# A change to a kernel

A Trainium2 kernel in raw Bass. Each change is traced through the code before it is run; then its result is given, and at the end why.

## The inputs

From the reference program:

~~~python
kernel_name = 'mk_gnn_resnorm_d4_gnn_r32_69cb88'
~~~

The reference program's inputs, by name, type and shape:

~~~text
x: float32 [3125, 128]
src: int32 [103125]
dst: int32 [103125]
edge_weight: float32 [103125]
L0_gnn_weight: float32 [128, 128]
L0_gnn_b: float32 [128]
L1_gnn_W: float32 [128, 128]
L1_gnn_att_src: float32 [4, 32]
L1_gnn_att_dst: float32 [4, 32]
L1_gnn_gat_bias: float32 [128]
L1_gnn_skip_W: float32 [128, 128]
L1_gnn_skip_b: float32 [128]
L1_gnn_ln_g: float32 [128]
L1_gnn_ln_b: float32 [128]
L2_gnn_Wq: float32 [128, 128]
L2_gnn_Wk: float32 [128, 128]
L2_gnn_Wv: float32 [128, 128]
L2_gnn_Wo: float32 [128, 128]
L3_gnn_w1_l: float32 [128, 256]
L3_gnn_w1_r: float32 [128, 256]
L3_gnn_b1: float32 [256]
L3_gnn_w2_l: float32 [256, 128]
L3_gnn_w2_r: float32 [256, 128]
L3_gnn_b2: float32 [128]
~~~

## The kernel

This version passes the check below. Parts that the changes do not touch are left out, as marked.

~~~python
from contextlib import ExitStack
import concourse.bass as bass
from concourse import mybir
F32 = mybir.dt.float32
BF16 = mybir.dt.bfloat16
I32 = mybir.dt.int32
I16 = mybir.dt.int16
ALU = mybir.AluOpType
ACT = mybir.ActivationFunctionType
AX_X = mybir.AxisListType.X
P = 128
N = 3125
D = 128
E = 103125
NT = -(-N // P)
NP = NT * P
REST = N - (NT - 1) * P
BANK = 512
CW = 400
NCW = NP // CW
HALF = NP // 2
HB = NCW // 2
UN = 5
HEADS = 4
PAIR = 64
C = D // HEADS
# ... lines 27 to 36 left out
LAPS = 4 * (NP // (4 * WD * LW))
# ... lines 38 to 43 left out
UNROLL = 4
EARLY = 2
# ... lines 46 to 51 left out
FULL_NODES = (NT - 1) * (C + 1)
# ... lines 53 to 106 left out
def edge_tables(nc, k):
    with ExitStack() as ctx:
# ... lines 109 to 113 left out
        BW = BT * P
# ... lines 115 to 145 left out
        end = sb("end", [P, WT])
        crowd = sb("crowd", [P, WT])
        first = sb("first", [P, WT])
        more = sb("more", [P, WT])
        past = sb("past", [P, WT])
        before = sb("before", [P, WT])
        nought = sb("nought", [P, 2 * (NP - ROWS) * NP // P])
        ps = ctx.enter_context(nc.psum_tensor("ps_tab", [P, 8, BANK], F32))
# ... lines 154 to 169 left out
        def _(sp):
# ... lines 171 to 184 left out
            sp.dma_start(k.X[0:REST, NT - 1, :], k.x[(NT - 1) * P:N, :]).then_inc(x_in, 16)
# ... lines 186 to 242 left out
        def _(dve):
# ... lines 244 to 269 left out
            def place(b):
# ... lines 271 to 285 left out
            def unpack_near(b):
                cols = slice(b * BW, (b + 1) * BW)
# ... lines 288 to 308 left out
            dve.wait_ge(summed, 1)
# ... lines 310 to 313 left out
        def _(pe):
# ... lines 315 to 348 left out
            pe.matmul(ps[:, 1, 16:16 + WT - 1], wrap[:], start[:, 1:WT], start=False, stop=True,
                      skip_group_check=True).then_inc(shifted, 1)
# ... lines 351 to 356 left out
            for q in range(1, WT):
                last = pe.matmul(ps[:, 1, 32 + q:32 + WT], ones[:], more[:, 0:WT - q], start=False, stop=True,
                                 skip_group_check=True)
            last.then_inc(summed, 1)
# ... lines 361 to 364 left out
        def _(act):
# ... lines 366 to 373 left out
            act.activation(pair[:, :, :, 1], ew[:], ACT.Copy).then_inc(ew_ready, 1)
            for v, column in ((0, k.col_ids), (1, k.col_weight)):
                act.wait_ge(cols_turned, v + 1)
                act.activation(column[:, 0:4 * P], ps[:, 2 + 2 * v, :], ACT.Copy).then_inc(cols_taken, 1)
                act.activation(column[:, 4 * P:ECOL], ps[:, 3 + 2 * v, 0:ECOL - 4 * P], ACT.Copy).then_inc(cols_taken, 1)
# ... lines 379 to 382 left out
            for b in range(BATCHES):
                cols = slice(b * BW, (b + 1) * BW)
# ... lines 385 to 389 left out
                act.activation(weight[:, cols], ps[:, 7, 0:BW], ACT.Copy).then_inc(taken, 1)
                act.wait_ge(turned, 2 * b + 2)
                act.activation(ids[:, cols], ps[:, 6, 0:BW], ACT.Copy).then_inc(taken, 1)
            flat_out(2, k.before)
def build_matrices(nc, k):
    with ExitStack() as ctx:
# ... lines 396 to 406 left out
        ps = ctx.enter_context(nc.psum_tensor("bm_ps", [P, 8, BANK], F32))
# ... lines 408 to 420 left out
        PIECES = (LAPS // UNROLL - 1) // EARLY
# ... lines 422 to 430 left out
        def each_crowded(eng, work, prepare=None, conclude=None):
# ... lines 432 to 489 left out
        def _(pe):
            pe.sem_inc(used, RING)
            pe.sem_inc(copied, 4)
            def products(lap, u, nth):
                def place(i, plane):
# ... lines 495 to 521 left out
        def _(act):
# ... lines 523 to 527 left out
            def copy_out(lap, u, nth):
                act.wait_ge(used, lap + (RING + 1))
                for h in range(2):
                    bank = BANKS * u + HALF_BANKS * h
                    act.wait_ge(stored[u][h], nth * 16 + 16)
                    act.activation(stage[:, u, HALF_LW * h:HALF_LW * (h + 1)].rearrange("p (b w) v c -> p b (w v c)", b=HALF_BANKS),
                                   ps[0:KEYS, bank:bank + HALF_BANKS, 0:PER_BANK * WIDE], ACT.Copy).then_inc(copied, 1)
# ... lines 535 to 547 left out
            def reload_early():
                for t in range(EARLY):
                    act.wait_ge(k.early_in[t], PIECES * 16)
# ... lines 551 to 558 left out
        def _(sp):
# ... lines 560 to 565 left out
            def load_early(t, n):
                sp.dma_start(k.pair[:, t, bass.ds(n * PIECE, PIECE)].rearrange("p (t h l) -> p t h l", t=1, l=SL),
                             k.weight_rs[:, t:t + 1, bass.ds(n * (HI // PIECES), HI // PIECES)]).then_inc(k.early_in[t], 16)
            with sp.Fori(0, 1) as some:
                four_laps(store, some)
            for t in range(EARLY):
                with sp.Fori(1 + t * PIECES, 1 + (t + 1) * PIECES) as some:
                    four_laps(store, some)
                    load_early(t, some - (1 + t * PIECES))
# ... lines 575 to 577 left out
def tile_columns(t, width=D, per_bank=4):
    return t // per_bank, (t % per_bank) * width
def flat(ps, columns=NP):
# ... lines 581 to 583 left out
def hold(eng, sem, value, held):
    eng.wait_ge(sem, value)
    eng.sem_inc(held, 1)
class Chain:
    def __init__(self, eng, sem):
        self.eng, self.sem, self.n = eng, sem, 0
    def step(self, ins):
        self.n += 1
        ins.then_inc(self.sem, 1)
        self.eng.wait_ge(self.sem, self.n)
# ... lines 594 to 601 left out
def gcn_gat_rows(nc, k, heads, cols, e, count):
    with ExitStack() as ctx:
# ... lines 604 to 607 left out
        TWO = 2
        WIDE = TWO * P
        SUPERS = -(-NT // TWO)
        LAST = SUPERS - 1
        RINGS = 6
# ... lines 613 to 618 stand in the diff
        GROUPS = ((0, 12), (12, 20), (20, 25))
        PLACES = (((0, 0, 3), (1, 3, 3), (2, 6, 3), (3, 9, 3)), ((4, 12, 3), (5, 15, 3), (6, 18, 2)),
                  ((7, 20, 3), (3, 23, 2)))
        TURNED = ((0, 12), (12, 25))
# ... lines 623 to 639 left out
        att = e_flat[:, UN * D:(UN + 2) * D].rearrange("p (s h c) -> p s h c", s=2, c=C)
        mixed = e_flat[:, (UN + 2) * D:(UN + 4) * D].rearrange("p (s h c) -> p s h c", s=2, c=C)
# ... lines 642 to 654 left out
        node = sb("gr_node", [P, TWO, TWO * (C + 1)])
        ps = ctx.enter_context(nc.psum_tensor("gr_ps", [P, 8, BANK], F32))
# ... lines 657 to 664 left out
        (set_up, looped, masked, bests, small, ranged, turned, raised, weighed, summed, drained, joined, kept, turned_n,
# ... lines 666 to 670 left out
        node_stored = [sem(f"gr_node_stored{i}") for i in range(TWO)]
# ... lines 672 to 674 left out
        both = k.ident[0:ROWS, :].rearrange("p (q c) -> p q c", c=PAIR)[:, :, 0:C + 1]
        def need(eng, what, value):
            if not isinstance(value, int) or value > 0:
                eng.wait_ge(what, value)
        def is_super(g, which):
            return isinstance(g, int) and g == which
        def width(g):
            return 1 if is_super(g, LAST) else TWO
        def slot(g, h):
            return h % TWO if is_super(g, LAST) else 0
        def places(g, h):
            first = slot(g, h) * P
            return slice(first, first + (REST if is_super(g, LAST) else WIDE))
        def rows(g):
# ... lines 689 to 700 stand in the diff
            if h < TWO:
                return g, h + TWO
            return (None if is_super(g, LAST) else g + 1), h - TWO
        def counts_done(g):
            return g * 5 + (2 * width(g) + 1)
        @block.sync
        def _(sp):
            def load(g, j):
                load_rows(sp, count[:, j, :], k.count_rs, g * TWO + j).then_inc(loaded[j], 16)
            def store_node(g, h):
                n = TWO * (C + 1)
                hold(sp, kept, g * HEADS + (h + 1), held_sp)
                sp.dma_start(k.node_d[:, h, bass.ds(g * (TWO * (C + 1)), n)], node[:, h % TWO, 0:n]
                             ).then_inc(node_stored[h % TWO], 16)
            def super_tile(g):
                if not is_super(g, 0):
                    store_node(g - 1, HEADS - 1)
                if is_super(g, LAST):
                    for i in range(TWO):
                        sp.wait_ge(node_stored[i], LAST * TWO * 16)
                    sp.dma_start(count[:, 1, 0:HEADS * FULL_NODES].rearrange("p (h c) -> p h c", h=HEADS), k.node_d
                                 ).then_inc(nodes_in, 16)
                hold(sp, turned_n, counts_done(g), held_sp)
                hold(sp, masked, g * TWO + width(g), held_sp)
                if not is_super(g, LAST):
                    for j in range(width(g + 1)):
                        load(g + 1, j)
                hold(sp, taken_n, counts_done(g), held_sp)
                w = width(g) * P
                sp.dma_start(counts_out[:, :, bass.ds(g * WIDE, w)], count_t[:, :, 0:w]).then_inc(stored, 16)
                if not is_super(g, LAST):
                    for h in range(HEADS - 1):
                        store_node(g, h)
# ... lines 734 to 740 left out
            load(0, 0)
            load(0, 1)
            sp.dma_start(k.skip_w[:], k.L1_gnn_skip_W).then_inc(next_in, 16)
            for n, v in enumerate((k.L1_gnn_gat_bias, k.L1_gnn_skip_b, k.L1_gnn_ln_g, k.L1_gnn_ln_b)):
# ... lines 745 to 751 stand in the diff
        def _(pool):
            pool.memset(big[:], BIG).then_inc(set_up, 1)
# ... lines 754 to 759 stand in the diff
                    pool.wait_ge(gcn_used, t + (1 - UN))
                    pool.tensor_copy(left[:, u, :].unsqueeze(1), k.X[:, bass.ds(t, 1), :]).then_inc(gcn_left, 1)
            def super_tile(g):
                for j in range(width(g)):
                    pool.wait_ge(loaded[j], g * 16 + 16)
                    own = count[:, j, bass.ds((g * TWO + j) * P, P)]
                    pool.tensor_tensor(own, own, k.ident[:], ALU.add).then_inc(looped, 1)
            super_tile(0)
# ... lines 768 to 770 left out
            with pool.Fori(TWO, LAST - 1) as g:
                super_tile(g)
            super_tile(LAST - 1)
            super_tile(LAST)
        @block.tensor
        def _(pe):
            def gcn_sums():
                def add_tile(u, tile):
                    for b in range(NCW):
                        last = pe.matmul(ps[:, b, 0:CW], left[:, u, :], tile[:, b * CW:(b + 1) * CW],
                                         start=False, stop=True, skip_group_check=True)
# ... lines 782 to 811 left out
            def mix(n):
# ... lines 813 to 815 left out
                        pe.wait_ge(heads_out, 1)
                    for i in range(tiles):
                        last = pe.matmul(ps[:, b, i * WIDTH:(i + 1) * WIDTH], XT[:, (first + i) * P:(first + i + 1) * P],
                                         mixing[:], start=True, stop=True)
# ... lines 820 to 839 stand in the diff
                first, blocks = ((0, CUT), (CUT, CUT), (2 * CUT, 1))[part]
                for j in range(width(g)):
                    for s in range(blocks):
                        bank = 0 if part == 2 else 3 * j + s // 4
# ... lines 844 to 850 left out
            def first_counts(g):
                pe.wait_ge(looped, g * TWO + width(g))
                need(pe, raised, g * (HEADS * PIECES))
                turn_counts(g, 0)
            def other_counts(g):
                pe.wait_ge(raised, g * (HEADS * PIECES) + PIECES)
                turn_counts(g, 1)
            def last_counts(g):
                pe.wait_ge(taken_n, g * 5 + (width(g) + 1))
                turn_counts(g, 2)
            def gather(g, h, s):
                for j in range(width(g)):
                    c = (slot(g, h) + j) * P
                    last = pe.matmul(ps[j * PAIR:j * PAIR + C + 1, 7, 0:rows(g)], heads[:, h, s, :], e[:, s, c:c + rows(g)],
                                     start=s == 0, stop=s == NT - 1, skip_group_check=True)
                return last
            def gather_first(g, h):
                u = g * HEADS + h
                pe.wait_ge(weighed, u * 2 + 1)
                need(pe, drained, u)
                for s in range(CUT):
                    gather(g, h, s)
            def gather_chunk(g, h, i):
                if i == RINGS:
                    pe.wait_ge(weighed, (g * HEADS + h) * 2 + 2)
                for s in range(i * BLOCKS, min(NT, (i + 1) * BLOCKS)):
                    last = gather(g, h, s)
                if i == PIECES - 1:
                    last.then_inc(summed, 1)
            def join(g, h):
                u = g * HEADS + h
                pe.wait_ge(drained, u + 1)
                need(pe, kept, u)
                pe.matmul(ps[:, 6, 0:TWO * (C + 1)], out_t[0:ROWS, :], both, start=True, stop=True
                          ).then_inc(joined, 1)
            def super_tile(g):
                for h in range(HEADS):
                    g0, h0 = (g, h - 1) if h else (g - 1, HEADS - 1)
                    before = h > 0 or not is_super(g, 0)
                    for i in range(RINGS):
                        turn_piece(g, h, i)
                    for i in range(RINGS, PIECES):
# ... lines 893 to 899 stand in the diff
                    if before:
                        join(g0, h0)
# ... lines 902 to 907 stand in the diff
                else:
                    pe.wait_ge(rows_kept, rows_parts(h - 1) + n + 1)
                first, end = GROUPS[n]
                for t in range(first, end, PER_BANK):
# ... lines 912 to 924 left out
            def turn_rows(h, half):
                for t in range(*TURNED[half]):
                    b, c = tile_columns(t)
                    last = pe.transpose(ps[:, b, c:c + P], cols[:, h, t:t + 1].to_broadcast([P, P]), k.ident[:])
# ... lines 929 to 964 left out
            turn_rows(2, 1)
            pe.wait_ge(rows_kept, rows_parts(2) + 1)
            turn_rows(3, 0)
            pe.wait_ge(rows_kept, rows_parts(3))
# ... lines 969 to 980 stand in the diff
                act.wait_ge(looped, g * TWO + (j + 1))
                need(act, bests, g * (2 * HEADS) - (1 - j))
                act.activation(closed[:, j], count[:, j], ACT.Relu, scale=-BIG, bias=big[:]).then_inc(masked, 1)
            def power(g, h, i):
                act.wait_ge(turned, (g * HEADS + h) * PIECES + (i + 1))
# ... lines 986 to 992 stand in the diff
                    need(act, stored, g * 16)
                    need(act, weighed, g * (2 * HEADS) - 1)
                else:
                    need(act, weighed, g * (2 * HEADS))
                w = width(g)
                for j in range(w if part < 2 else 1):
                    act.wait_ge(turned_n, g * 5 + (part * w + j + 1))
                    if part < 2:
                        act.activation(count_t[:, part * CUT:(part + 1) * CUT, j * P:(j + 1) * P],
                                       ps[:, 3 * j:3 * j + 3, :].rearrange("p b (s c) -> p (b s) c", c=P), ACT.Copy
                                       ).then_inc(taken_n, 1)
                    else:
                        act.activation(count_t[:, 2 * CUT, 0:w * P], ps[:, 0, 0:w * P], ACT.Copy).then_inc(taken_n, 1)
            def drain(g, h):
# ... lines 1007 to 1020 stand in the diff
                    before = h > 0 or not is_super(g, 0)
                    for i in range(PIECES):
                        power(g, h, i)
                    if before:
                        drain(g0, h0)
# ... lines 1026 to 1038 stand in the diff
                act.activation(src_rows[:, h, cut], flat(ps)[:, cut], ACT.Copy).then_inc(rows_kept, 1)
            def take_early(j):
                act.wait_ge(turned_n, j + 1)
                for bank, banks, s in EARLY_BANKS[j]:
                    last = act.activation(count_t[:, s:s + banks * PER_BANK, j * P:(j + 1) * P],
                                          ps[:, bank:bank + banks, :].rearrange("p b (s c) -> p (b s) c", c=P), ACT.Copy)
                last.then_inc(taken_n, 1)
            def keep_turned(h, half):
                cut = slice(TURNED[half][0] * P, TURNED[half][1] * P)
                act.wait_ge(rows_made, rows_parts(h) + half + 1)
                act.activation(src_rows[:, h, cut], flat(ps)[:, cut], ACT.Copy, scale=4.0).then_inc(rows_kept, 1)
            def take_sums(piece):
                cut = slice(2 * piece * CW, 2 * (piece + 1) * CW)
                act.activation(agg[:, cut].rearrange("p (b c) -> p b c", c=CW), ps[:, 2 * piece:2 * piece + 2, 0:CW],
                               ACT.Copy).then_inc(sums_by_act, 1)
            def deviate(n):
                tiles = slice(*GROUPS[n])
                act.wait_ge(var_ready, n + 1)
                act.activation(norm.root[:, tiles], norm.var[:, tiles], ACT.Sqrt, scale=1.0 / D, bias=eps[:]
                               ).then_inc(root_ready, 1)
            def take_x(n):
                first, end = GROUPS[n]
                act.wait_ge(x_turned, n + 1)
                act.activation(XT[:, first * P:end * P], flat(ps)[:, first * P:end * P], ACT.Copy).then_inc(xt_out, 1)
            def take_heads(n):
                act.wait_ge(headed, n + 1)
                for b, first, tiles in PLACES[n]:
                    own = slice(first, first + tiles)
                    mixed = ps[:, b, 0:tiles * WIDTH].rearrange("p (s w) -> p s w", w=WIDTH)
                    act.activation(heads[:, :, own, 0:C].rearrange("p h s c -> p s h c"),
                                   mixed[:, :, 0:D].rearrange("p s (h c) -> p s h c", c=C), ACT.Copy)
                    last = act.activation(cols[:, :, own].rearrange("p k s -> p s k"), mixed[:, :, D:WIDTH], ACT.Copy)
                last.then_inc(heads_out, 1)
            act.dma_start(gcn_w[:], k.L0_gnn_weight).then_inc(weights_in, 16)
            act.dma_start(gcn_bias[:], k.L0_gnn_b.rearrange("(p a) -> p a", a=1)).then_inc(weights_in, 16)
            act.dma_start(mixing[:, 0:D], k.L1_gnn_W).then_inc(weights_in, 16)
# ... lines 1075 to 1081 stand in the diff
            act.activation(out_t[:, 0:1], eps[:], ACT.Sqrt)
            act.wait_ge(gcn_used, NT)
            take_sums(0)
            take_sums(2)
            for b in range(NCW):
                act.wait_ge(layered, b + 1)
                act.activation(HT[:, b * CW:(b + 1) * CW], ps[:, b, 0:CW], ACT.Relu, bias=gcn_bias[:]).then_inc(rectified, 1)
            mask(0, 0)
            deviate(0)
            take_early(0)
            mask(0, 1)
# ... lines 1093 to 1103 left out
            for n in range(len(GROUPS)):
                take_heads(n)
            for h in range(BY_PRODUCT, HEADS):
                for half in range(2):
                    keep_turned(h, half)
# ... lines 1109 to 1117 stand in the diff
                cut = slice(2 * piece * CW, 2 * (piece + 1) * CW)
                dve.tensor_copy(agg[:, cut].rearrange("p (b c) -> p b c", c=CW), ps[:, 2 * piece:2 * piece + 2, 0:CW]
                                ).then_inc(sums_by_dve, 1)
            def add_x(n):
                first, end = GROUPS[n]
                dve.wait_ge(turned_h, -(-end // PER_BANK))
                steps.step(dve.tensor_tensor(T[:, first:end], tiles_of(ps)[:, first:end], k.X[:, first:end], ALU.add))
            def measure(n):
                first, end = GROUPS[n]
                own = slice(first, end)
# ... lines 1128 to 1136 left out
            def scale(n):
                first, end = GROUPS[n]
                own = slice(first, end)
# ... lines 1140 to 1147 left out
            def best(g, h, j):
                if is_super(g, 0):
                    hold(dve, rows_kept, rows_parts(h + 1), held)
                hold(dve, masked, g * TWO + (j + 1), held)
                done = g * (2 * HEADS) + (width(g) * h + j)
                if not isinstance(done, int) or done:
                    hold(dve, bests, done, held)
                n = columns(g)
                dve.tensor_tensor_reduce(out=unread[:, 0:n], in0=src_rows[:, h, 0:n],
                                         in1=closed[:, j, 0:n], scale=1.0, scalar=FLOOR, op0=ALU.subtract, op1=ALU.max,
                                         accum_out=best_u[:, h % TWO, j:j + 1]).then_inc(bests, 1)
            def level(g, pair):
                w = width(g)
                hs = slice(TWO * pair, TWO * pair + TWO)
                at = bass.ds(g * TWO, w)
                minus_d = cols[:, HEADS + TWO * pair:HEADS + TWO * pair + TWO, at]
                shifts = cols[:, 2 * HEADS:4 * HEADS, at].rearrange("p (k h) s -> p k h s", k=2)[:, :, hs]
                bound = under[:, :, 0:w]
                done = (g * TWO + pair) * 2
# ... lines 1167 to 1170 left out
                dve.wait_ge(small, done + 1)
                dve.scalar_tensor_tensor(bound, bound, 0.2, bound, ALU.mult, ALU.min).then_inc(small, 1)
                dve.wait_ge(small, done + 2)
                dve.tensor_tensor(bounds_u[:, :, hs, 0:w], bound.unsqueeze(1).to_broadcast([P, 2, TWO, w]), shifts, ALU.add
                                  ).then_inc(levelled, 1)
            def slot_free(g, h):
                return 1 if is_super(g, LAST) and h else 0
            def span(g, h):
                u = g * HEADS + h
                need(dve, turned, (u - slot_free(g, h)) * PIECES)
                dve.wait_ge(levelled, g * TWO + (h // TWO + 1))
                n = columns(g)
                for j in range(width(g)):
                    last = dve.tensor_scalar(r[:, slot(g, h) + j, 0:n], src_rows[:, h, 0:n], bounds_u[:, 1, h, j:j + 1],
                                             bounds_u[:, 0, h, j:j + 1], ALU.add, ALU.max)
                last.then_inc(ranged, 1)
            def weigh(g, h, first, last):
                part = e[:, first:last, places(g, h)]
                dve.scalar_tensor_tensor(part, part, 1.0, count_t[:, first:last, places(g, 0)], ALU.min, ALU.mult
                                         ).then_inc(weighed, 1)
            def weigh_first(g, h):
                dve.wait_ge(raised, (g * HEADS + h) * PIECES + RINGS)
                if h == 0:
                    dve.wait_ge(taken_n, g * 5 + width(g))
                weigh(g, h, 0, CUT)
            def weigh_rest(g, h):
                dve.wait_ge(raised, (g * HEADS + h) * PIECES + PIECES)
                if h == 0:
                    dve.wait_ge(taken_n, counts_done(g))
                weigh(g, h, CUT, NT)
            def add_own(g):
                for j in range(TWO):
                    dve.wait_ge(loaded[j], g * 16 + 16)
                    own = count[:, j, (g * TWO + j) * P:(g * TWO + j + 1) * P]
                    dve.tensor_tensor(own, own, k.ident[:], ALU.add).then_inc(looped, 1)
            def first_super():
                for h in range(TWO):
                    for j in range(TWO):
                        best(0, h, j)
                level(0, 0)
                span(0, 0)
                best(0, 2, 0)
                best(0, 2, 1)
# ... lines 1214 to 1230 stand in the diff
                best(1, 1, 1)
                level(1, 0)
            def super_tile(g):
                for h in range(HEADS):
                    span(g, h)
                    if h:
                        weigh_rest(g, h - 1)
                    else:
                        weigh_rest(g - 1, HEADS - 1)
                    g2, h2 = next_best(g, h)
                    best(g2, h2, 0)
                    if not h % TWO:
                        weigh_first(g, h)
                    if width(g2) > 1:
                        best(g2, h2, 1)
                    if h % TWO:
                        weigh_first(g, h)
                        level(g2, h2 // TWO)
            steps = Chain(dve, normed)
            dve.wait_ge(weights_in, 5 * 16)
            for s in range(2):
                last = dve.tensor_tensor(mixed[:, s], mixing[:, 0:D].rearrange("p (h c) -> p h c", c=C), att[:, s], ALU.mult
# ... lines 1253 to 1274 left out
            with dve.Fori(1, LAST - 1) as g:
                super_tile(g)
            super_tile(LAST - 1)
            span(LAST, 0)
            weigh_rest(LAST - 1, HEADS - 1)
            best(LAST, 2, 0)
            span(LAST, 1)
# ... lines 1282 to 1301 stand in the diff
            return ctx.enter_context(nc.sbuf_tensor(name, shape, dt))
        def sem(name):
            return ctx.enter_context(nc.semaphore(name))
        RING = 4
        PIECES = ((4, 0, 4), (5, 4, 4), (6, 8, 4), (4, 12, 4), (5, 16, 4), (6, 20, 4), (4, 24, 1))
        NPIECE = len(PIECES)
        FREE_AT = (0, 0, 0, 1, 2, 3, 4)
        LAPS = NT // RING - 1
# ... lines 1310 to 1342 left out
        node = ring[3][:, 0:HEADS * FULL_NODES].rearrange("p (h t c) -> p h t c", h=HEADS, c=C + 1)
        ps = ctx.enter_context(nc.psum_tensor("ar_ps", [P, 8, BANK], F32))
        loaded = [sem(f"ar_loaded{u}") for u in range(RING)]
        (big_set, left_ready, masked, scored, bounds, bounded, raised, weighed, turned, taken, summed, kept,
# ... lines 1347 to 1359 left out
        def each_tile_of(eng, step, first=0):
# ... lines 1361 to 1368 left out
        def _(sp):
# ... lines 1370 to 1377 left out
            with sp.Fori(0, LAPS) as lap:
                for u in range(RING):
                    t = lap * RING + u
                    sp.wait_ge(weighed, t * 2 + (2 * RING + 2))
                    load(t + RING, u)
            for t in range(LAPS * RING, NT - RING):
                sp.wait_ge(weighed, t * 2 + (2 * RING + 2))
                load(t + RING, t % RING)
            load_sources(sp, k, ring[0], 0).then_inc(ring_in[0], 16)
            for u in range(1, UN):
                sp.wait_ge(weighed, (NT - UN + u) * 2 + (2 * RING + 2))
# ... lines 1389 to 1410 left out
        def _(pe):
# ... lines 1412 to 1442 left out
            def score(t, u, s):
                pe.wait_ge(left_ready, t + 1)
                pe.wait_ge(bounds, t * 2 + (s + 2))
                for b in range(HB):
                    cols = slice(s * HALF + b * CW, s * HALF + (b + 1) * CW)
                    last = pe.matmul(ps[:, b, 0:CW], left[:, u % RING, :], k.XT[:, cols], start=True, stop=True)
                last.then_inc(scored, 1)
            def turn_piece(t, u, i):
                bank, first, n = PIECES[i]
                halves = 1 if (first + n) * P <= HALF else 2
                pe.wait_ge(weighed, t * 2 + (2 * RING + halves))
                pe.wait_ge(taken, t * NPIECE + (NPIECE + FREE_AT[i]))
                for j in range(n):
                    last = pe.transpose(ps[:, bank, j * P:(j + 1) * P],
                                        p[:, u % 2, (first + j) * P:(first + j + 1) * P], k.ident[:])
                last.then_inc(turned, 1)
            def gather(t, i):
                bank, first, n = PIECES[i]
                pe.wait_ge(taken, t * NPIECE + (NPIECE + i + 1))
                if i == 0:
                    pe.wait_ge(kept, t + 1)
# ... lines 1464 to 1466 left out
                if i == NPIECE - 1:
                    last.then_inc(summed, 1)
# ... lines 1469 to 1510 left out
            pe.wait_ge(kept, NT + 1)
# ... lines 1512 to 1525 left out
        def _(act):
            act.sem_inc(taken, NPIECE)
            def mask(t, u, lap):
                act.wait_ge(loaded[u], lap * 16 + 16)
                if not isinstance(t, int) or t > 1:
                    act.wait_ge(bounds, t * 2 + 1)
                act.activation(closed[:, u % 2], counts[u], ACT.Relu, scale=-BIG, bias=big[:]).then_inc(masked, 1)
            def raise_halves(t, u):
                act.wait_ge(bounded, t + 1)
                for s in range(2):
                    half = p[:, u % 2, s * HALF:(s + 1) * HALF]
                    act.activation(half, half, ACT.Exp, scale=-1.0, bias=low[:, u % 2]).then_inc(raised, 1)
            def take(t, i):
                bank, first, n = PIECES[i]
                act.wait_ge(turned, t * NPIECE + (2 * NPIECE + i + 1))
                act.activation(pt[:, i, 0:n * P], ps[:, bank, 0:n * P], ACT.Copy).then_inc(taken, 1)
# ... lines 1542 to 1550 left out
            def take_turned(n, turned_by, out, before=0):
                first, end = (ENDS if before else GROUPS)[n]
                act.wait_ge(turned_by, before + n + 1)
                act.activation(k.XT[:, first * P:end * P], flat(ps)[:, first * P:end * P], ACT.Copy).then_inc(out, 1)
# ... lines 1555 to 1559 left out
            def normalise_tiles(layer, n, first, end, dst, ready):
                act.wait_ge(mean_ready, layer * len(GROUPS) + n + 1)
                for t in range(first, end):
                    last = act.activation(dst[:, t], T[:, t], ACT.Identity, scale=norm.root[:, t:t + 1],
                                          bias=norm.mean[:, t:t + 1])
                last.then_inc(ready, 1)
            def take_query(b):
                act.wait_ge(query_made, b + 1)
                act.activation(QN[:, b * CW:(b + 1) * CW], ps[:, CHUNK_BANK[b], 0:CW], ACT.Copy).then_inc(query_out, 1)
            def take_values(j):
                first, end = j * PER_BANK, min(NT, (j + 1) * PER_BANK)
                act.wait_ge(values_made, j + 1)
                act.activation(values[:, first:end].rearrange("p t d -> p (t d)"), ps[:, 4 + j % 4, 0:(end - first) * D],
                               ACT.Copy).then_inc(values_out, 1)
# ... lines 1574 to 1576 left out
            act.activation(turned_w[:].rearrange("p n d -> p (n d)"), ps[:, 7, 0:3 * D], ACT.Copy).then_inc(w_out, 1)
# ... lines 1578 to 1581 left out
            act.activation(joint[:, 1], ps[:, 7, D:2 * D], ACT.Copy, scale=0.5).then_inc(joint_out, 1)
# ... lines 1583 to 1603 left out
            act.activation(norm.root[:], norm.var[:], ACT.Sqrt, scale=1.0 / D, bias=eps[:, 1:2]).then_inc(root_ready, 1)
            act.wait_ge(mean_ready, 2 * NG + 1)
            for first, end in ((SHARE, ENDS[1][1]), ENDS[2]):
                for t in range(first, end):
                    last = act.activation(k.X[:, t], mixed[:, t], ACT.Identity, scale=norm.root[:, t:t + 1],
                                          bias=norm.mean[:, t:t + 1])
# ... lines 1610 to 1613 left out
        def _(dve):
            dve.sem_inc(bounds, 2)
            dve.sem_inc(weighed, 2 * RING)
            dve.sem_inc(kept, 1)
# ... lines 1618 to 1694 left out
            def weigh(t, u, s):
                dve.wait_ge(raised, t * 2 + (s + 1))
                half = slice(s * HALF, (s + 1) * HALF)
                dve.tensor_tensor_reduce(out=p[:, u % 2, half], in0=p[:, u % 2, half], in1=counts[u % RING][:, half],
                                         scale=1.0, scalar=0.0, op0=ALU.mult, op1=ALU.add,
                                         accum_out=z_u[:, u % 2, s:s + 1]).then_inc(weighed, 1)
            def keep(t, u):
                dve.wait_ge(weighed, t * 2 + (2 * RING + 2))
                dve.tensor_scalar(z[:, 0:1], z_u[:, u % 2, 0:1], z_u[:, u % 2, 1:2], 1e-30, ALU.add, ALU.max
                                  ).then_inc(mixed_step, 1)
                dve.wait_ge(mixed_step, t * 3 + 1)
                dve.reciprocal(z[:, 1:2], z[:, 0:1]).then_inc(mixed_step, 1)
                dve.wait_ge(mixed_step, t * 3 + 2)
                dve.wait_ge(summed, t + 1)
                own = mixed[:, bass.ds(t, 1), :]
                dve.scalar_tensor_tensor(own, ps[:, 7, 0:D].unsqueeze(1), z[:, 1:2], k.X[:, bass.ds(t, 1), :], ALU.mult,
                                         ALU.add).then_inc(kept, 1)
                dve.wait_ge(kept, t + 2)
                dve.bn_stats(norm.s6[:, bass.ds(t, 1), :].rearrange("p t c -> p (t c)"),
                             own.rearrange("p t d -> p (t d)")).then_inc(mixed_step, 1)
# ... lines 1715 to 1785 left out
def sage_rows(nc, k, ring, ring_in, left, parts, counts_head):
    with ExitStack() as ctx:
# ... lines 1788 to 1791 left out
        LAPS = NT // UN
# ... lines 1793 to 1814 left out
        ps = ctx.enter_context(nc.psum_tensor("sage_ps", [P, 8, BANK], F32))
# ... lines 1816 to 1827 left out
        def last_bank(t):
            return min(NCW - 1, ((t + 1) * P - 1) // CW)
        def wait_sums(eng, n, b):
            if b < NCW - 1:
                eng.wait_ge(bank_summed, n * (NCW - 1) + b + 1)
            else:
                eng.wait_ge(used, UN + (n + 1) * NT)
        @block.sync
        def _(sp):
# ... lines 1837 to 1847 left out
            for n in (0, 2, 1):
# ... lines 1849 to 1853 left out
                if full < end:
                    sp.dma_start(k.out[(NT - 1) * P:N, :], T[0:REST, NT - 1, :]).then_inc(stored, 16)
# ... lines 1856 to 1886 left out
        def _(pe):
            pe.sem_inc(used, UN)
            def sums(n, u, left_parts, right, opens=False, signals=False):
                for b in range(NCW):
                    if opens and n:
                        pe.wait_ge(own_out, b + 1)
                    for i, part in enumerate(left_parts):
                        last = pe.matmul(ps[:, b, 0:CW], part, right[:, columns(b)], start=opens and i == 0, stop=True,
                                         skip_group_check=True)
# ... lines 1896 to 1916 left out
            def layers():
# ... lines 1918 to 1927 left out
                for j in range(YB):
                    for t in range(j * PER_BANK, min(NT, (j + 1) * PER_BANK)):
                        pe.wait_ge(hid, NCW + last_bank(t) + 1)
# ... lines 1931 to 1940 left out
            def finish():
                for j in range(YB):
                    for t in range(j * PER_BANK, min(NT, (j + 1) * PER_BANK)):
                        pe.wait_ge(gated, last_bank(t) + 1)
                        c = t % PER_BANK * D
                        pe.matmul(ps[:, j, c:c + D], gate[:, t * P:(t + 1) * P], k.ident[:], start=True, stop=True)
                        last = pe.matmul(ps[:, j, c:c + D], k.ident[:], k.X[:, t, :], start=False, stop=True,
                                         skip_group_check=True)
# ... lines 1949 to 1960 left out
        def _(dve):
# ... lines 1962 to 2006 left out
            def add_own(b):
                dve.wait_ge(meant, b + 1)
                dve.tensor_tensor(gate[:, columns(b)], gate[:, columns(b)], own_t[:, columns(b)], ALU.add
                                  ).then_inc(z_ready, 1)
# ... lines 2011 to 2054 left out
        def _(act):
# ... lines 2056 to 2064 left out
            for h in range(2):
                for b in range(NCW):
                    act.wait_ge(made, h * NCW + b + 1)
                    act.activation(hidden[:, h, columns(b)], ps[:, b, 0:CW], ACT.Relu, bias=b1[:, h:h + 1]).then_inc(hid, 1)
            for b in range(NCW):
                act.wait_ge(own_made, b + 1)
                act.activation(own_t[:, columns(b)], ps[:, b, 0:CW], ACT.Identity, bias=b2[:]).then_inc(own_out, 1)
# ... lines 2072 to 2082 left out
            def write_rows(n, first, end):
                act.wait_ge(mean_ready, n + 1)
                for t in range(first, end):
                    last = act.activation(T[:, t], tiles_of(ps)[:, t], ACT.Identity, scale=norm.root[:, t:t + 1],
                                          bias=norm.mean[:, t:t + 1])
# ... lines 2088 to 2103 left out
def program(nc, ins, out):
# ... lines 2105 to 2117 left out
    with ExitStack() as ctx:
# ... lines 2119 to 2149 left out
        k.last_node = sb("last_node", [P, HEADS, C + 1])
        with (nc.sbuf_tensor("heads", [P, HEADS, NT, C + 1], F32) as heads,
              nc.sbuf_tensor("att_cols", [P, 4 * HEADS, NT], F32) as cols,
              nc.sbuf_tensor("exponentials", [P, NT, 2 * P], F32) as e):
# ... lines 2154 to 2183 left out
~~~

## The check

Each version is built for the chip and then run in the instruction-level simulator with its race detector on. The run must end, and the outputs must be finite and agree with the reference within bounds. A version can fail by a data race, a semaphore race, a deadlock, NaN or inf, wrong values, a read of memory that it has not written, or a refusal by the build. The simulator fills memory that was never written with NaN and refuses most reads of bytes that still belong to an earlier tile.

## Change 1, to the kernel above

~~~diff
--- before.py
+++ after.py
@@ -613,6 +613,7 @@
         BLOCKS = 2
         PIECES = -(-NT // BLOCKS)
         CUT = RINGS * BLOCKS
+        PER_PIECE = -(-NT // (PIECES - RINGS))
         ROWS = PAIR + C + 1
         FLOOR = -1.0e29
         WIDTH = D + 4 * HEADS
@@ -689,12 +690,16 @@
             return REST if is_super(g, LAST) else P
         def columns(g):
             return NP if is_super(g, LAST) else N
-        def each_super(eng, work):
+        def each_super(eng, work, last):
             work(0)
             with eng.Fori(1, LAST - 1) as g:
                 work(g)
             work(LAST - 1)
-            work(LAST)
+            last()
+        def ring_bank(g, h, i):
+            return (h * PIECES + i if is_super(g, LAST) else i) % RINGS
+        def last_bank(h):
+            return 7 - h % TWO
         def rows_parts(h):
             return 3 * min(h, BY_PRODUCT) + 2 * max(h - BY_PRODUCT, 0)
         def next_best(g, h):
@@ -745,7 +750,7 @@
                 sp.dma_start(k.vecs[:, n], v.partition_broadcast(P)).then_inc(next_in, 16)
             for n, v in enumerate((k.L2_gnn_Wq, k.L2_gnn_Wk, k.L2_gnn_Wv, k.L2_gnn_Wo)):
                 sp.dma_start(k.wjoin[:, n], v).then_inc(next_in, 16)
-            each_super(sp, super_tile)
+            each_super(sp, super_tile, lambda: super_tile(LAST))
             sp.wait_ge(stored, SUPERS * 16)
             sp.wait_ge(nodes_in, 16)
         @block.gpsimd
@@ -754,6 +759,7 @@
             pool.memset(eps[:], EPS_LN).then_inc(set_up, 1)
             pool.tensor_copy(left, k.X[:, 0:UN, :]).then_inc(gcn_left, 1)
             pool.memset(heads[:], 1.0).then_inc(set_up, 1)
+            pool.memset(k.last_node[:], 1.0).then_inc(set_up, 1)
             with pool.Fori(1, NT // UN) as lap:
                 for u in range(UN):
                     t = lap * UN + u
@@ -820,20 +826,22 @@
                 last.then_inc(headed, 1)
             def turn_piece(g, h, i):
                 u = g * HEADS + h
+                chained = is_super(g, LAST) and h > 0
                 if i == 0:
                     pe.wait_ge(ranged, u + 1)
-                    need(pe, raised, u * PIECES)
+                    if not chained:
+                        need(pe, raised, u * PIECES)
                     if h == 0:
                         pe.wait_ge(taken_n, g * 5 + width(g))
                     if h == 1:
                         pe.wait_ge(taken_n, counts_done(g))
-                if i >= RINGS:
+                if i >= RINGS or chained:
                     pe.wait_ge(raised, u * PIECES + (i - RINGS + 1))
                 n = rows(g)
                 for s in range(i * BLOCKS, min(NT, (i + 1) * BLOCKS)):
                     for j in range(width(g)):
                         c = s % BLOCKS * WIDE + j * P
-                        last = pe.transpose(ps[:, i % RINGS, c:c + n], r[0:n, slot(g, h) + j, s * P:(s + 1) * P],
+                        last = pe.transpose(ps[:, ring_bank(g, h, i), c:c + n], r[0:n, slot(g, h) + j, s * P:(s + 1) * P],
                                             k.ident[0:n, 0:n])
                 last.then_inc(turned, 1)
             def turn_counts(g, part):
@@ -893,7 +901,7 @@
                         if before:
                             gather_chunk(g0, h0, i)
                         turn_piece(g, h, i)
-                    if h == HEADS - 1 and not is_super(g, LAST):
+                    if h == HEADS - 1:
                         first_counts(g + 1)
                     if h == 0:
                         other_counts(g)
@@ -902,6 +910,40 @@
                     if h == 0:
                         last_counts(g)
                     gather_first(g, h)
+            def gather_last(h, first, end):
+                u = LAST * HEADS + h
+                if first == 0:
+                    pe.wait_ge(weighed, u * 2 + 1)
+                    if h == 0:
+                        pe.wait_ge(drained, u)
+                    else:
+                        pe.wait_ge(kept, u + 1 - TWO)
+                if first <= CUT < end:
+                    pe.wait_ge(weighed, u * 2 + 2)
+                for s in range(first, end):
+                    last = pe.matmul(ps[0:REST, last_bank(h), 0:C + 1], e[:, s, places(LAST, h)], heads[:, h, s, :],
+                                     start=s == 0, stop=s == NT - 1, skip_group_check=True)
+                if end == NT:
+                    last.then_inc(summed, 1)
+            def last_super():
+                g = LAST
+                for i in range(RINGS):
+                    turn_piece(g, 0, i)
+                for i in range(RINGS, PIECES):
+                    gather_chunk(g - 1, HEADS - 1, i)
+                    turn_piece(g, 0, i)
+                other_counts(g)
+                join(g - 1, HEADS - 1)
+                last_counts(g)
+                for h in range(1, HEADS):
+                    for i in range(RINGS):
+                        turn_piece(g, h, i)
+                    for i in range(RINGS, PIECES):
+                        done = (i - RINGS) * PER_PIECE
+                        gather_last(h - 1, done, min(NT, done + PER_PIECE))
+                        turn_piece(g, h, i)
+                gather_last(HEADS - 1, 0, CUT)
+                gather_last(HEADS - 1, CUT, NT)
             def source_rows(h, n):
                 if h == 0:
                     pe.wait_ge(xt_out, n + 1)
@@ -969,12 +1011,9 @@
             turn_rows(3, 1)
             pe.wait_ge(rows_kept, rows_parts(HEADS))
             pe.matmul(ps[:, 7, 0:P], k.zeros[:, 0:P], k.zeros[:, 0:P], start=True, stop=True).then_inc(opened, 1)
-            pe.wait_ge(set_up, 3)
+            pe.wait_ge(set_up, 4)
             pe.wait_ge(padded, 1)
-            each_super(pe, super_tile)
-            for i in range(RINGS, PIECES):
-                gather_chunk(LAST, HEADS - 1, i)
-            join(LAST, HEADS - 1)
+            each_super(pe, super_tile, last_super)
         @block.scalar
         def _(act):
             def mask(g, j):
@@ -986,7 +1025,7 @@
                 w = width(g) * rows(g)
                 for s in range(i * BLOCKS, min(NT, (i + 1) * BLOCKS)):
                     c = s % BLOCKS * WIDE
-                    last = act.activation(e[:, s, places(g, h)], ps[:, i % RINGS, c:c + w], ACT.Exp, bias=cols[:, h, s:s + 1])
+                    last = act.activation(e[:, s, places(g, h)], ps[:, ring_bank(g, h, i), c:c + w], ACT.Exp, bias=cols[:, h, s:s + 1])
                 last.then_inc(raised, 1)
             def take_counts(g, part):
                 if part == 0:
@@ -1007,14 +1046,12 @@
                 act.wait_ge(summed, g * HEADS + (h + 1))
                 act.activation(out_t[:], ps[:, 7, 0:P], ACT.Copy).then_inc(drained, 1)
             def keep(g, h):
-                w = width(g)
                 act.wait_ge(joined, g * HEADS + (h + 1))
-                if is_super(g, LAST):
-                    place = k.last_node[:, h, :]
-                else:
-                    need(act, node_stored[h % TWO], (g * TWO + h // TWO) * 16)
-                    place = node[:, h % TWO, :]
-                act.activation(place, ps[:, 6, 0:w * (C + 1)], ACT.Copy).then_inc(kept, 1)
+                need(act, node_stored[h % TWO], (g * TWO + h // TWO) * 16)
+                act.activation(node[:, h % TWO, :], ps[:, 6, 0:TWO * (C + 1)], ACT.Copy).then_inc(kept, 1)
+            def keep_last(h):
+                act.wait_ge(summed, LAST * HEADS + (h + 1))
+                act.activation(k.last_node[0:REST, h, :], ps[0:REST, last_bank(h), 0:C + 1], ACT.Copy).then_inc(kept, 1)
             def super_tile(g):
                 for h in range(HEADS):
                     g0, h0 = (g, h - 1) if h else (g - 1, HEADS - 1)
@@ -1026,13 +1063,31 @@
                     if h == 0:
                         take_counts(g, 1)
                         take_counts(g, 2)
-                    if h == (2 if is_super(g, 0) else 1) and not is_super(g, LAST):
+                    if is_super(g, 0):
+                        if h == 1:
+                            mask(1, 0)
+                        if h == 2:
+                            mask(1, 1)
+                    elif h == 1:
                         for j in range(width(g + 1)):
                             mask(g + 1, j)
-                    if h == HEADS - 1 and not is_super(g, LAST):
+                    if h == HEADS - 1:
                         take_counts(g + 1, 0)
                     if before:
                         keep(g0, h0)
+            def last_super():
+                g = LAST
+                for i in range(PIECES):
+                    power(g, 0, i)
+                drain(g - 1, HEADS - 1)
+                take_counts(g, 1)
+                take_counts(g, 2)
+                keep(g - 1, HEADS - 1)
+                for h in range(1, HEADS):
+                    for i in range(PIECES):
+                        power(g, h, i)
+                    keep_last(h - 1)
+                keep_last(HEADS - 1)
             def keep_rows(h, n):
                 cut = slice(GROUPS[n][0] * P, GROUPS[n][1] * P)
                 act.wait_ge(rows_made, rows_parts(h) + n + 1)
@@ -1075,7 +1130,7 @@
             for s, a in ((0, k.L1_gnn_att_src), (1, k.L1_gnn_att_dst)):
                 act.dma_start(att[:, s].rearrange("p h c -> p (h c)"), a.rearrange("h c -> (h c)").partition_broadcast(P)
                              ).then_inc(weights_in, 16)
-            act.wait_ge(set_up, 3)
+            act.wait_ge(set_up, 4)
             act.wait_ge(watt_step, 3)
             act.activation(wide_watt[:], watt[:, 0:HEADS].unsqueeze(2).to_broadcast([P, HEADS, P]), ACT.Copy, scale=0.8
                            ).then_inc(spread, 1)
@@ -1109,9 +1164,7 @@
             act.activation(out_t[:, 0:1], eps[:], ACT.Exp)
             act.wait_ge(opened, 1)
             act.wait_ge(heads_out, len(GROUPS))
-            each_super(act, super_tile)
-            drain(LAST, HEADS - 1)
-            keep(LAST, HEADS - 1)
+            each_super(act, super_tile, last_super)
         @block.vector
         def _(dve):
             def take_sums(piece):
@@ -1214,17 +1267,17 @@
                 best(0, 3, 0)
                 weigh_first(0, 0)
                 span(0, 1)
+                weigh_rest(0, 0)
                 best(0, 3, 1)
                 level(0, 1)
-                weigh_rest(0, 0)
                 weigh_first(0, 1)
+                add_own(1)
                 span(0, 2)
                 weigh_rest(0, 1)
-                add_own(1)
+                best(1, 0, 0)
                 weigh_first(0, 2)
                 span(0, 3)
                 weigh_rest(0, 2)
-                best(1, 0, 0)
                 best(1, 0, 1)
                 weigh_first(0, 3)
                 best(1, 1, 0)
@@ -1282,20 +1335,20 @@
             weigh_first(LAST, 0)
             best(LAST, 3, 0)
             level(LAST, 1)
+            span(LAST, 2)
             weigh_rest(LAST, 0)
-            span(LAST, 2)
             weigh_first(LAST, 1)
             weigh_rest(LAST, 1)
             span(LAST, 3)
-            for h in range(2, HEADS):
-                weigh_first(LAST, h)
-                weigh_rest(LAST, h)
             dve.wait_ge(next_in, 9 * 16)
             dve.tensor_tensor(k.vecs[:, 0], k.vecs[:, 0], k.vecs[:, 1], ALU.add)
             dve.wait_ge(turned_n, counts_done(LAST))
             dve.wait_ge(masked, LAST * TWO + 1)
             dve.tensor_tensor(count[:, 0].rearrange("p (t d) -> p t d", d=D), k.X[:],
                               k.vecs[:, 3].unsqueeze(1).to_broadcast([P, NT, D]), ALU.add)
+            for h in range(2, HEADS):
+                weigh_first(LAST, h)
+                weigh_rest(LAST, h)
 def attend_rows(nc, k, deg, ring, ring_in, left_head, parts_head, counts_head):
     with ExitStack() as ctx:
         def sb(name, shape, dt=F32):
~~~

### Trace

1. Hunks in order.
- Constants: `PER_PIECE = -(-25 // 7)` = 4.
- Helpers: `each_super` takes a `last` callable; `ring_bank` rotates PSUM banks 0..5 in the LAST super (12); `last_bank` gives 7, 6, 7, 6.
- SP: passes a lambda, same work.
- Pool: memsets `k.last_node`, fourth `set_up` increment.
- PE: `turn_piece` gains `chained`; `first_counts` loses a guard; `gather_last` and `last_super` are new; it waits `set_up` 4.
- ACT: `power` uses `ring_bank`; `keep` loses its LAST branch; `keep_last` and `last_super` are new; `mask(1,0)` moves to head 1; `set_up` 4.
- DVE: reorders in `first_super` and in the LAST tail.

2. Constants: NT=25, REST=53, RINGS=6, PIECES=13, CUT=12, LAST=12. For LAST, u=48..51 and width is 1. `slot` is h%2, so e columns are 0:53, 128:181, 0:53, 128:181.

3. Is every source block gathered once? At i=6..12, `done` is 0,4,...,24 and the end is 4,...,24,25. That covers 25 blocks. `first <= CUT < end` holds only for (12,16). The tail calls (0,12) and (12,25) place the second wait correctly as well, since 12<12 is false. `summed` rises once per head, when `end == NT`, giving 49..52.

4. Matmul form: lhsT is `e[:, s, places]` [128,53], rhs is `heads[:, h, s, :]` [128,33], and the output is [53,33] at partitions 0:53. The old path produced the transpose in bank 7 and rejoined it through `both`. Both forms sum over source partitions, so the values and their layout in `last_node` agree. By the Trainium skill's PSUM page, the start matmul clears written bits over the bank and the quadrants it writes; each group has its bank to itself, so nothing else loses bits. The output is 33 fp32 columns, inside one bank.

5. Ring banks. Head 0 uses i%6 as before, and head 1 piece 0 lands in 13%6=1. The preceding user of a bank is always six pieces back. The wait `u * PIECES + (i - RINGS + 1)` for head 1, i=0 is 637-5=632, meaning pieces through head 0's index 7 are raised; index 7 sits in bank 1. For i=5, bank 0 and value 637: head 0's piece 12 is raised. At i=12 of head 3 the value is 663+7=670, piece 6 of the same head, and both are in bank 3. The writer and reader name the same bank through one function.

6. Do the counts collide with the ring? `other_counts(12)` uses banks 0..2 after raised 637, and part 2 uses bank 0. Head 1's i==0 waits `taken_n` 63, kept outside the `chained` test. ACT has read all of those first.

7. Banks 6 and 7. `gather_last(0)` writes bank 7 after `drained` 48, which `drain(11,3)` supplies. `gather_last(1)` writes bank 6 after `kept` 49+1-2=48, that is `keep(11,3)`, the reader of the join output. `gather_last(2)` waits 49 = `keep_last(0)`, bank 7. `gather_last(3)` waits 50 = `keep_last(1)`, bank 6. No PE write meets an ACT read in one bank.

8. `power` waits only on `turned`, so what protects e from being overwritten while gathers read it? Head 0 pieces 0..5 follow `gather_first(11,3)`, and pieces 6..12 each follow `gather_chunk(11,3,i)`, which reads those very blocks. Head 1 writes the other half after all of them. Head 2 overwrites head 0's columns, but all of `gather_last(0)` is issued before head 2's first turn. Head 3 likewise follows `gather_last(1)`. Matmuls complete in program order according to the TensorE page, so a `turned` increment covers earlier reads.

9. LAST tail on DVE. `span(12,2)` waits turned (50-1)*13=637, head 0 fully turned. That needs `gather_chunk(11,3,6)`, whose weighed 96 comes from `weigh_rest(11,3)`, issued earlier. `weigh_rest(12,0)` then needs raised 637 and taken_n 63; ACT supplies both after `drain(11,3)`. PE head 1 at i=6 wants weighed 97, at i=9 weighed 98: both come before any wait of DVE on head 1's remaining turns. `weigh_first(12,1)` and `weigh_rest(12,1)` need raised 643 and 650. `span(12,3)` needs turned 650. No cycle.

10. The vecs and count block now precedes the weighing of heads 2 and 3. `next_in` 144 is nine early DMAs (1+4+4). `turned_n` 63 is complete before PE starts head 1. `masked` 25 is `mask(12,0)`, done in super 11. None depends on heads 2 or 3. The write over `count[:, 0]` follows its last transpose and mask, and `weigh` reads `count_t`, another buffer. PE head 3 merely waits weighed 101 and 102 a little longer.

11. ACT tail: powers of head h, then `keep_last(h-1)` waiting summed 48+h. PE issues that sum before `turn_piece(12,h,12)`, so ACT is never ahead of a missing producer. At the end `gather_last(3,0,12)` needs weighed 103 and kept 50; `keep_last(3)` waits summed 52. All arrive.

12. `first_super`: weigh_rest(0,0) needs raised 13 and taken_n 5, which PE and ACT reach in head 0 without later DVE work. `add_own(1)` waits loaded 32; SP loads after turned_n 5 and masked 2, both available. PE needs only weighed 3 before that, given by `weigh_first(0,1)`.

13. Does the early `best(1,0,0)` hang? It waits masked 3 and bests 8. Eight bests precede it. `mask(1,0)` sits after powers of (0,1) and `drain(0,0)`; it waits looped 3, from `add_own(1)`, and bests 7, so `best(0,3,0)` has left `closed[:, 0]`. `drain(0,0)` needs weighed 2, already given. `mask(1,1)` waits bests 8 and looped 4 at head 2, and is used by `best(1,0,1)` at a later point. So the order closes.

14. Its output `best_u[:, 0, 0]` was read by `level(0,1)`, which is earlier on DVE. Part of `level` (lines 1167 to 1170) is left out, but its printed later steps wait `small`, and its place before `best(1,0,0)` is printed.

15. `looped` has two incrementing engines. DVE supplies 3 and 4; Pool's g=2 increments need loaded 48, whose DMA SP issues after turned_n for super 1, itself behind looped 4. Pool's 1 and 2 lead to turned_n 5 and so to the load DVE waits for. The order is forced.

16. `last_node` rows 53..127 are no longer written by ACT. Pool's memset to 1.0 fills all 128 first, and ACT's `set_up` 4 orders `keep_last` after it. Numerator and denominator are finite there. Intermediate `set_up` values are all Pool's, in one sequence.

17. Removed `drain`/`join` for LAST: `joined` and `drained` stop at 48, and no printed wait asks more. `kept` still ends at 52. SP's `store_node(11,3)` waits 48. `keep` for g≤11 is unchanged in effect. `first_counts(g + 1)` runs with g=11 at most.

18. Weighing: no fault found. The riskiest new access is head h's chained transposes sharing ring banks with head h-1's unread pieces; it is closed by `pe.wait_ge(raised, u * PIECES + (i - RINGS + 1))` with `ring_bank` on both sides. Second is the reuse of banks 6 and 7, closed by `pe.wait_ge(kept, u + 1 - TWO)`. Remaining doubt lies in left-out lines. The forecast is a pass.

Verdict before the run: it passes the check (chance of passing: 88 in 100).

### Result

The version passed the check. It also gave the right result on a Trainium2 chip.

## Why change 1 passed

A near version failed with a data race:

~~~text
PsumBankConflict: PSUM bank conflict (core 0): PE WRITE(gr_ps) and the earlier Activation READ(gr_ps) both use PSUM bank 7, partitions 0-31, and nothing orders them: the earlier instruction is Activation instruction #1774 and engine PE is only synchronized with Activation instructions through #1773.
Prior Instruction I-5390 : ACT Activation wait:S[gr_summed]>=49 out=[dt.float32@last_node_set:[[132, 53], [1, 33]]] in=[dt.float32@gr_ps_set+3584:[[4096, 53], [1, 33]], 0, 1, 0] func=ActivationFunctionType.Copy  update:S[gr_kept]++1
[cut]
~~~

From that version to this one:

~~~diff
--- before.py
+++ after.py
@@ -699,7 +699,6 @@
         def ring_bank(g, h, i):
             return (h * PIECES + i if is_super(g, LAST) else i) % RINGS
-        def last_sums(h):
-            first = h % TWO * PAIR
-            return slice(first, first + C + 1)
+        def last_bank(h):
+            return 7 - h % TWO
         def rows_parts(h):
             return 3 * min(h, BY_PRODUCT) + 2 * max(h - BY_PRODUCT, 0)
@@ -918,10 +917,10 @@
                     if h == 0:
                         pe.wait_ge(drained, u)
-                    if h >= TWO:
+                    else:
                         pe.wait_ge(kept, u + 1 - TWO)
                 if first <= CUT < end:
                     pe.wait_ge(weighed, u * 2 + 2)
                 for s in range(first, end):
-                    last = pe.matmul(ps[0:REST, 7, last_sums(h)], e[:, s, places(LAST, h)], heads[:, h, s, :],
+                    last = pe.matmul(ps[0:REST, last_bank(h), 0:C + 1], e[:, s, places(LAST, h)], heads[:, h, s, :],
                                      start=s == 0, stop=s == NT - 1, skip_group_check=True)
                 if end == NT:
@@ -1053,5 +1052,5 @@
             def keep_last(h):
                 act.wait_ge(summed, LAST * HEADS + (h + 1))
-                act.activation(k.last_node[0:REST, h, :], ps[0:REST, 7, last_sums(h)], ACT.Copy).then_inc(kept, 1)
+                act.activation(k.last_node[0:REST, h, :], ps[0:REST, last_bank(h), 0:C + 1], ACT.Copy).then_inc(kept, 1)
             def super_tile(g):
                 for h in range(HEADS):
~~~

The easiest place to break is the PSUM bank shared by PE's new sums and ACT's reads of the previous head. `gather_last(1)` is issued while `keep_last(0)` may still be reading. Here `return 7 - h % TWO` puts head 0 in bank 7 and head 1 in bank 6. The `else:` branch with `pe.wait_ge(kept, u + 1 - TWO)` orders each reuse: head 1 waits 48 (`keep(11, 3)`, the last reader of bank 6), head 2 waits 49 (`keep_last(0)`, bank 7) and head 3 waits 50 (`keep_last(1)`, bank 6).

The near version kept every head in bank 7 and separated consecutive heads only by columns through `last_sums`. Its head 1 met neither the `drained` wait nor the `if h >= TWO:` wait. The message shows ACT reading offset 3584, which is 7 * 512, on `gr_summed` >= 49: this is `keep_last(0)`. PE's write is not printed by instruction; likely it is `gather_last(1)`. The message says both use bank 7, partitions 0-31, unordered. The deciding rule is a skill page's, and the message applies it: PSUM is guarded by bank and quadrant, and disjoint columns still collide. The passing version also ran correctly on the chip; the near version's chip behaviour is not run.

The trace in hindsight. The forecast was right. Step 7 decided it, with the banks and the `kept` values 48, 49, 50; step 18 ranked this risk second, behind the ring banks. Step 5's "always six pieces back" is false: head 1's pieces 0, 1 and 5 use banks 1, 2 and 0, last written by the count transposes; step 6 covers this with `taken_n` 63. Step 12's "PE needs only weighed 3 before that" is false if it means the load: `last_counts(0)`, which brings `turned_n` to 5, comes before `gather_first(0, 0)`, the first `weighed` wait, for 1. Step 9's "ACT supplies both after `drain(11,3)`" is false for raised 637, which `power(12, 0, 12)` completes before that drain; only `taken_n` 63 comes after it. None of these changes the outcome. Step 14 rested partly on left-out lines of `level`. The pass settles that doubt for the check, and the chip run gave the right result.

To carry over. When matmul sums that were drained one head at a time begin to overlap the read of the previous head, check each head's PSUM bank and quadrant, not its columns, and check that the wait before each reuse covers that bank's last reader, including for the second head.
